# A change to a kernel

A Trainium2 kernel in raw Bass. Each change is traced through the code before it is run; then its result is given, and at the end why.

## The inputs

From the reference program:

~~~python
kernel_name = 'mk_seq_postln_d1_jaxref_r8_bd0da1'
_drawn_inputs = setup_inputs
def setup_inputs(seed: int=0):
    np.random.seed(seed)
    _w = jnp.asarray
    def _L0_attn_setup():
        import jax, jax.numpy as jnp
        import numpy as np
        B, T, D, H = (4, 256, 128, 16)
        HD = D // H
        EPS = 1e-05
        NEG = 10000000000.0
        key = jax.random.key(seed)
        k1, k2, k3 = jax.random.split(key, 3)
        return {'target': jax.random.normal(k1, (B, T, D), dtype=jnp.float32), 'w_qkv': jax.random.normal(k2, (D, 3 * D), dtype=jnp.float32) * 0.02, 'w_proj': jax.random.normal(k3, (D, D), dtype=jnp.float32) * (0.02 / np.sqrt(24.0)), 'b_proj': jnp.zeros((D,), dtype=jnp.float32), 'ln_gamma': jnp.ones((D,), dtype=jnp.float32), 'ln_beta': jnp.zeros((D,), dtype=jnp.float32)}
    _L0_attn_in = _L0_attn_setup()
    def _L0_ffn_setup():
        import jax, jax.numpy as jnp
        import numpy as np
        B, S, D, E, F = (2, 128, 128, 14, 256)
        key = jax.random.key(seed)
        k0, k1, k2, k3 = jax.random.split(key, 4)
        h = jax.random.normal(k0, (B, S, D), jnp.float32)
        gate_w = jax.random.normal(k1, (E, D), jnp.float32) * 0.02
        w1 = jax.random.normal(k2, (E, D, F), jnp.float32) * (1.0 / np.sqrt(D).astype(np.float32))
        b1 = jnp.zeros((E, F), jnp.float32)
        w2 = jax.random.normal(k3, (E, F, D), jnp.float32) * (1.0 / np.sqrt(F).astype(np.float32))
        b2 = jnp.zeros((E, D), jnp.float32)
        return {'h': h, 'gate_w': gate_w, 'w1': w1, 'b1': b1, 'w2': w2, 'b2': b2}
    _L0_ffn_in = _L0_ffn_setup()
    _d = {'L0_attn_target': _L0_attn_in['target'], 'L0_attn_w_qkv': _L0_attn_in['w_qkv'], 'L0_attn_w_proj': _L0_attn_in['w_proj'], 'L0_attn_b_proj': _L0_attn_in['b_proj'], 'L0_attn_ln_gamma': _L0_attn_in['ln_gamma'], 'L0_attn_ln_beta': _L0_attn_in['ln_beta'], 'L0_ffn_gate_w': _L0_ffn_in['gate_w'], 'L0_ffn_w1': _L0_ffn_in['w1'], 'L0_ffn_b1': _L0_ffn_in['b1'], 'L0_ffn_w2': _L0_ffn_in['w2'], 'L0_ffn_b2': _L0_ffn_in['b2']}
    _x0 = _d['L0_attn_target']
    _d['L0_attn_target'] = jax.random.normal(jax.random.fold_in(jax.random.key(seed), 1), (16, 256, 128), dtype=_x0.dtype)
    del _x0
    return _d
def setup_inputs(seed=0):
    import zlib
    import numpy as np
    out = dict(_drawn_inputs(seed))
    spreads = {'L0_attn_b_proj': (0.0, 0.1),
     'L0_attn_ln_gamma': (1.0, 0.2),
     'L0_attn_ln_beta': (0.0, 0.1),
     'L0_ffn_b1': (0.0, 0.349),
     'L0_ffn_b2': (0.0, 0.1)}
    factors = {'L0_attn_w_qkv': 8.0, 'L0_attn_w_proj': 8.0}
    for name, (base, spread) in spreads.items():
        noise = np.random.default_rng([zlib.crc32(name.encode()), seed]).standard_normal(out[name].shape)
        drawn = base * np.exp(spread * noise) if base else spread * noise
        out[name] = jnp.asarray(drawn.astype(out[name].dtype))
    for name, factor in factors.items():
        out[name] = (out[name] * factor).astype(out[name].dtype)
    return out
~~~

## The kernel

This version passes the check below. Parts that the changes do not touch are left out, as marked.

~~~python
from contextlib import ExitStack
import concourse.bass as bass
from concourse import mybir
F32 = mybir.dt.float32
BF16 = mybir.dt.bfloat16
U32 = mybir.dt.uint32
I32 = mybir.dt.int32
ALU = mybir.AluOpType
ACT = mybir.ActivationFunctionType
X = mybir.AxisListType.X
P = 128
H = 16
EPS = 1e-5
NEG = -1e30
def after(eng, sem, count):
    if not isinstance(count, int) or count > 0:
        eng.wait_ge(sem, count)
def transformer_layer(nc, x, w_qkv, w_proj, b_proj, ln_gamma, ln_beta, gate_w, w1, b1, w2, b2, out):
    B, T, D = x.shape
    E, _, F = w1.shape
    HD = D // H
    SCALE = float(HD) ** -0.5
    TT = T // P
    NT = B * TT
# ... lines 25 to 27 left out
    assert D == P and T == 2 * P and H * HD == P
    N = B * T
    REGION = N + P
# ... lines 31 to 36 stand in the diff
        return not isinstance(s, int) or 0 <= s < TILES
    sorted_rows = nc.dram_tensor("sorted_rows", (E * REGION + P, ROW), F32, kind="Internal").ap()
    results = nc.dram_tensor("results", (2 * N, D), F32, kind="Internal").ap()
    x_tiles = x.rearrange("b (i p) d -> b p i d", p=P)
    out_chunks = out.rearrange("(c b) (i p) d -> c p (b i) d", b=2, p=P)
    with ExitStack() as ctx:
        def sb(name, shape, dt=F32):
            return ctx.enter_context(nc.sbuf_tensor(name, shape, dt))
        def ps(name, shape, dt=F32):
            return ctx.enter_context(nc.psum_tensor(name, shape, dt))
        def sem(name):
            return ctx.enter_context(nc.semaphore(name))
# ... lines 49 to 63 left out
        bias2 = sb("bias2", [P, E * D])
        earlier = sb("earlier", [P, P], BF16)
        ones_bf = sb("ones_bf", [P, P], BF16)
        region_at = sb("region_at", [P, E])
# ... lines 68 to 74 stand in the diff
        part_h = sb("part_h", [P, 2, T], BF16)
        part_m = sb("part_m", [P, 2, T], BF16)
        part_l = sb("part_l", [P, 2, T], BF16)
# ... lines 78 to 104 left out
        x2_all = sb("x2_all", [P, B, TT * D])
# ... lines 106 to 113 left out
        seen = sb("seen", [P, E], BF16)
# ... lines 115 to 118 left out
        pad_row = sb("pad_row", [P, E], I32)
        rounded = sb("rounded", [P, E], I32)
        tiles_i = sb("tiles_i", [P, E], I32)
        tiles = sb("tiles", [P, E])
        ones_e = sb("ones_e", [P, E])
        tiles_end = sb("tiles_end", [P, E])
        ended = sb("ended", [P, E])
        skip = sb("skip", [P, E])
        skipped = sb("skipped", [P, E])
# ... lines 128 to 134 stand in the diff
        exp2 = sb("exp2", [P, NT])
        esum = sb("esum", [P, NT])
        wgt = sb("wgt", [P, NT, 2])
        rows = sb("rows", [P, XR, ROW])
# ... lines 139 to 149 stand in the diff
        rstd3 = sb("rstd3", [P, CH])
        S = [ps(f"S{i}", [P, 1024]) for i in range(2)]
        M = [ps(f"M{i}", [P, 512]) for i in range(2)]
        O = ps("O", [P, 512])
        G = ps("G", [P, 512])
        G_bf = G[:, :].bitcast(BF16)
# ... lines 156 to 214 left out
        numbered = sem("numbered")
        iotas = sem("iotas")
        chosen_done = sem("chosen_done")
        both_done = sem("both_done")
        seen_done = sem("seen_done")
# ... lines 220 to 223 left out
        scattered = [sem(f"scattered{i}") for i in range(3)]
        counts_ready = sem("counts_ready")
        table = sem("table")
# ... lines 227 to 233 stand in the diff
        rows_turned = sem("rows_turned")
        rows_copied = sem("rows_copied")
# ... lines 236 to 241 stand in the diff
        h_ready = sem("h_ready")
# ... lines 243 to 254 stand in the diff
                body(t, t % 3, t // 3)
            with eng.Fori(0, (LAST - FIRST) // 3) as i:
                for k in range(3):
                    body(i * 3 + (FIRST + k), (FIRST + k) % 3, i + (FIRST + k) // 3)
            for t in range(LAST, B + 5):
                body(t, t % 3, t // 3)
        def run_tiles(eng, body):
            for s in range(XR):
                body(s, s % XR, s // XR)
            with eng.Fori(0, TILES // XR - 1) as i:
                for k in range(XR):
# ... lines 266 to 271 stand in the diff
            if p % 2:
                M_UNITS.append((0, 2 * p - 2, 4))
# ... lines 274 to 278 left out
        def wait_apart(eng, sem, count, *more):
            if not isinstance(count, int):
                count = eng.to_reg(count)
            elif count <= 0:
                return
# ... lines 284 to 289 stand in the diff
            sp.dma_start(wqk_raw[:, :], w_qkv).then_inc(weights_in, 16)
            sp.dma_start(gate_raw[:, :], gate_w).then_inc(weights_in, 16)
            sp.dma_start(wproj[:, :], w_proj).then_inc(weights_in, 16)
            for to, row in ((bproj_all, b_proj), (gamma_all, ln_gamma), (beta_all, ln_beta)):
                sp.dma_start(to[:, :], row.rearrange("(o d) -> o d", o=1).broadcast_to([P, D])).then_inc(weights_in, 16)
            def body(t, r, lap):
                if on(t):
                    after(sp, xT_ready, t - 2)
                    sp.dma_start(xin[:, r], x_tiles[t]).then_inc(x_in[r], 16)
                if on(t - 2):
                    after(sp, residuals, 2 * (t - 4))
                    sp.dma_start(xres[:, (r - 2) % 3], x_tiles[t - 2]).then_inc(xres_in[(r - 2) % 3], 16)
                if on(t):
                    stepped = t + 1 if isinstance(t, int) else sp.to_reg(t + 1)
                    after(sp, s_ready, NP * (t - 2))
                    for done, parts in (
                        (h_split, ((q_stack, part_h, 0, (0, 1, 3)), (k_stack, part_h, 1, (0, 2, 4)))),
                        (m_split, ((q_stack, part_m, 0, (2, 5)), (k_stack, part_m, 1, (1, 5)))),
                        (l_split, ((q_stack, part_l, 0, (4,)), (k_stack, part_l, 1, (3,)))),
                    ):
                        sp.wait_ge(done, stepped)
                        if done is h_split and isinstance(t, int) and t == 0:
                            sp.wait_ge(consts_p, 3)
                        for stack, part, which, places in parts:
                            for n in places:
                                sp.dma_start(stack[HD * n:HD * n + HD, r], part[:, which]).then_inc(stacked, 16)
# ... lines 316 to 351 stand in the diff
            pool.memset(causal_neg[:, :], 0.0).then_inc(consts, 1)
            pool.memset(minus_half[:, :], -0.5).then_inc(consts, 1)
# ... lines 354 to 359 left out
            pool.memset(v_aug[:, :, :, :, HD:HD + 1], 1.0).then_inc(consts, 1)
            pool.wait_ge(consts, 7)
# ... lines 362 to 375 stand in the diff
                for u in range(NP):
                    s, n = s_unit(t, u)
                    if on(s):
                        wait_apart(pool, exp_done, NP * s + n + 1)
                        for at, step in ((0, T), (2 * T, P)):
                            diag = probs[:, n, at:at + 2 * step].rearrange("p (h q) -> p h q", h=2)[:, :, 0:P]
                            last = pool.affine_select(out=diag, in_=diag, compare_op=ALU.is_ge, fill=0.0, base=0,
                                                      pattern=[[0, 2], [1, P]], channel_multiplier=-1)
                        last.then_inc(masked, 1)
                    if u == 0 and on(t - 4):
                        pool.wait_ge(var_done, t - 3)
                        pool.tensor_tensor(rstd[:, :], var_eps[:, :], minus_half[:, 0:TT], ALU.pow).then_inc(rstd_done, 1)
                    if u == 1 and on(t - 4):
                        pool.wait_ge(yn_done, t - 3)
                        pool.tensor_tensor(yg[:, :, :], yn[:, :, :], gamma_all[:, None, :].broadcast_to([P, TT, D]),
                                           ALU.mult).then_inc(yg_done, 1)
                        pool.wait_ge(yg_done, t - 3)
                        pool.tensor_tensor(ys[:, :, :], yg[:, :, :], x_beta[:, :, :], ALU.add).then_inc(ys_done, 1)
                    if u == 3 and on(t):
                        after(pool, stacked, 16 * 12 * t)
                        pool.wait_ge(m_split, t + 1)
                        pool.tensor_tensor(part_l[:, :, :], rest[:, :, :], part_m[:, :, :], ALU.subtract).then_inc(l_split, 1)
                    if u == 3 and on(t - 4):
                        pool.wait_ge(var2_done, t - 3)
                        pool.tensor_tensor(rstd2[:, :], var_eps2[:, :], minus_half[:, 0:TT], ALU.pow).then_inc(rstd2_done, 1)
                    if u == 4 and on(t - 3):
                        pool.wait_ge(xres_in[r], 16 * lap)
                        after(pool, y_ready, t - 3)
                        xr = xres[:, (r - 3) % 3]
                        pool.tensor_tensor(x_bproj[:, :, :], xr, bproj_all[:, None, :].broadcast_to([P, TT, D]),
                                           ALU.add).then_inc(residuals, 1)
                        after(pool, ys_done, t - 3)
                        pool.tensor_tensor(x_beta[:, :, :], xr, beta_all[:, None, :].broadcast_to([P, TT, D]),
                                           ALU.add).then_inc(residuals, 1)
                    if u in (1, 3, 5, 6) and on(t - 5):
                        n = (1, 3, 5, 6).index(u)
# ... lines 412 to 417 stand in the diff
            def send(s, q, turn):
# ... lines 419 to 430 stand in the diff
            act.dma_start(by_expert[:, :, 0:F], w1.rearrange("e d f -> d e f")).then_inc(experts_in, 16)
            act.dma_start(layer2[:, :].rearrange("p (e c d) -> p e c d", e=E, c=FC),
# ... lines 433 to 436 left out
            act.dma_start(bias2[:, :], b2.rearrange("(o e) d -> o (e d)", o=1).broadcast_to([P, E * D])).then_inc(experts_in, 16)
            act.wait_ge(consts, 8)
            def body(t, r, lap):
                for u in range(NP):
                    s, n = s_unit(t, u)
                    if on(s):
                        act.wait_ge(s_ready, NP * s + n + 1)
                        after(act, pv_done, 4 * s - 4 + n // 2 + 1)
                        act.activation(probs[:, n], S[n % 2][:, 0:3 * T], ACT.Exp, scale=SCALE).then_inc(exp_done, 1)
                    if u == 1 and on(t):
                        act.wait_ge(xT_ready, t + 1)
                        act.copy(xT[:, r], G[:, 0:T]).then_inc(xT_copied, 1)
                    if u == 2 and on(t):
                        act.wait_ge(qk_ready, t + 1)
                        after(act, stacked, 16 * 12 * t)
                        act.copy(part_h[:, :, :], G[:, :].rearrange("p (w q) -> p w q", w=2)).then_inc(h_split, 1)
# ... lines 453 to 459 left out
                    if u == 3 and on(t):
                        act.wait_ge(v_ready, t + 1)
                        act.copy(v_aug[:, r, :, :, 0:HD],
                                 G[:, 0:T].rearrange("p (i h d) -> p i h d", i=TT, h=H)).then_inc(v_copied, 1)
                    if u == 5 and on(t - 4):
                        act.wait_ge(x2T_ready, t - 3)
                        act.copy(x2T[:, (r - 4) % 3], G[:, 0:T]).then_inc(x2T_copied, 1)
                        act.wait_ge(x2_done, t - 3)
                        act.copy(x2[:, (r - 4) % 3, 1, :, 0:D], x2[:, (r - 4) % 3, 0, :, 0:D]).then_inc(x2_twice, 1)
                    if u == 6 and on(t - 3):
                        act.wait_ge(on_turned, t - 2)
                        act.copy(heads_n_t[:, :], G[:, 0:T]).then_inc(on_copied, 1)
                    if u == 6 and on(t - 4):
                        act.copy(x2_all[:, t - 4].rearrange("p (i d) -> p i d", i=TT), x2[:, (r - 4) % 3, 0, :, 0:D]).then_inc(x2_kept, 1)
# ... lines 474 to 484 left out
            def layers(s, q, turn):
                if is_tile(s):
                    act.wait_ge(rows_turned, s + 1)
                    after(act, h_ready, 2 * s - 2)
                    act.copy(rows_t[:, q % 2], (G, O)[q % 2][:, 0:P]).then_inc(rows_copied, 1)
                if is_tile(s - 1):
                    after(act, layer2_done, s - 2)
                    for f in range(FC):
                        act.wait_ge(h_ready, FC * (s - 1) + f + 1)
# ... lines 494 to 505 stand in the diff
            dve.memset(k_stack[SHIFT:P, :], 1.0).then_inc(consts_p, 1)
            dve.memset(ones_bf[:, :], 1.0).then_inc(numbered, 1)
            dve.memset(ones_e[:, :], 1.0).then_inc(numbered, 1)
            dve.memset(seen[:, :], 0.0).then_inc(seen_done, 1)
# ... lines 510 to 515 stand in the diff
            dve.wait_ge(iotas, 4)
            dve.tensor_copy(tile_no[:, :], tile_no_i[:, :]).then_inc(numbered, 1)
            dve.wait_ge(gate_turned, 1)
            dve.tensor_copy(gate_t[:, :], G[:, 0:E]).then_inc(consts_v, 1)
            def body(t, r, lap):
                for u in range(NP):
                    if u == 0 and on(t - 5):
                        dve.wait_ge(rank_ready, t - 4)
                        dve.tensor_tensor(row_of[:, :, :], G[:, 0:TT * E].rearrange("p (i e) -> p i e", i=TT),
                                          region_at[:, None, :].broadcast_to([P, TT, E]), ALU.add).then_inc(rank_read, 1)
                        dve.tensor_tensor(seen[:, :], seen[:, :], both[:, 0], ALU.add).then_inc(row_done, 1)
                        dve.wait_ge(rank_read, t - 4)
                        for i in range(TT):
                            dve.tensor_tensor(row_chosen[:, 2 * i:2 * i + 2], chosen[:, i],
                                              row_of[:, i, None, :].broadcast_to([P, 2, E]), ALU.mult).then_inc(row_done, 1)
                        dve.wait_ge(row_done, (TT + 2) * (t - 5) + TT + 1)
                        dve.tensor_reduce(row_f[:, :], row_chosen[:, :, :], X, ALU.add).then_inc(row_done, 1)
                        dve.tensor_tensor(seen[:, :], seen[:, :], both[:, 1], ALU.add).then_inc(seen_done, 1)
# ... lines 534 to 539 stand in the diff
                            dve.bn_stats(stats[:, i], y[:, i]).then_inc(stats_done, 1)
                        for i in range(TT):
# ... lines 542 to 544 left out
                        dve.tensor_scalar(var_eps[:, :], moments[:, :, 1], EPS, None, ALU.add).then_inc(var_done, 1)
                    if u < NM // 2 and on(t - 1):
                        for i in (2 * u, 2 * u + 1):
                            half, h0, nh = M_UNITS[i]
# ... lines 549 to 551 left out
                            dve.tensor_reduce(row_max[:, (r - 1) % 3, h0:h0 + nh, half],
                                              M[i % 2][:, :].rearrange("p (h k) -> p h k", h=nh), X, ALU.max).then_inc(m_reduced, 1)
# ... lines 554 to 564 left out
                    if u == 2 and on(t - 4):
                        dve.wait_ge(ys_done, t - 3)
                        for i in range(TT):
                            dve.bn_stats(stats2[:, i], ys[:, i]).then_inc(stats2_done, 1)
# ... lines 569 to 572 left out
                        dve.tensor_scalar(var_eps2[:, :], moments2[:, :, 1], EPS, None, ALU.add).then_inc(var2_done, 1)
# ... lines 574 to 592 left out
                    if u == 6 and on(t - 1):
# ... lines 594 to 598 left out
                        dve.scalar_tensor_tensor(out=shift[:, b, 1], in0=row_max[:, b], scalar=-1.0, in1=shift[:, b, 0],
                                                 op0=ALU.mult, op1=ALU.subtract).then_inc(shift_made, 1)
                    if u == 7 and on(t - 4):
# ... lines 602 to 604 left out
                        dve.tensor_copy(logits[:, (r - 4) % 3], G[:, T:T + TT * E].rearrange("p (i e) -> p i e", i=TT)).then_inc(logits_done, 1)
# ... lines 606 to 615 left out
                        for k in range(2):
                            dve.tensor_tensor(chosen[:, :, k], top_i_f[:, :, k, None].broadcast_to([P, TT, E]),
                                              expert_no[:, None, :].broadcast_to([P, TT, E]), ALU.is_equal).then_inc(chosen_done, 1)
                        dve.wait_ge(chosen_done, 2 * (t - 3))
                        dve.tensor_tensor(both[:, :, :], chosen[:, :, 0], chosen[:, :, 1], ALU.add).then_inc(both_done, 1)
                    if u == 7 and on(t - 3):
# ... lines 622 to 624 left out
                        dve.tensor_tensor(y[:, :, :], G[:, 0:T].rearrange("p (i d) -> p i d", i=TT), x_bproj[:, :, :],
                                          ALU.add).then_inc(y_ready, 1)
            run(dve, body)
            dve.wait_ge(top_kept, 2 * B)
# ... lines 629 to 631 left out
            dve.tensor_scalar(esum[:, :], exp2[:, :], 1.0, None, ALU.add).then_inc(wt, 1)
            dve.wait_ge(wt, 1)
# ... lines 634 to 641 stand in the diff
            wait_apart(dve, table, 2)
# ... lines 643 to 649 stand in the diff
            dve.tensor_tensor(skipped[:, :], ended[:, :], skip[:, :], ALU.mult).then_inc(table, 1)
            dve.tensor_reduce(n_ended[:, :], ended[:, :], X, ALU.add).then_inc(table, 1)
            dve.wait_ge(table, 8)
# ... lines 653 to 707 stand in the diff
            pe.wait_ge(weights_in, 96)
            pe.transpose(G[:, 0:E], gate_raw[:, :], ident[0:E, 0:E]).then_inc(gate_turned, 1)
            pe.wait_ge(consts_v, 2)
            def scores(t, r, s, n):
                after(pe, exp_done, NP * s + n - 1)
# ... lines 713 to 724 left out
            def maxima(t, r, i):
                half, h0, nh = M_UNITS[i]
# ... lines 727 to 738 left out
            def values(t, r, s, k):
# ... lines 740 to 745 left out
                at = (k % 2) * T
# ... lines 747 to 756 left out
            def body(t, r, lap):
                for u in range(NP):
# ... lines 759 to 761 left out
                    if u == 0 and on(t - 5):
                        pe.wait_ge(both_done, t - 4)
                        pe.wait_ge(seen_done, t - 4)
                        if on(t - 4):
                            pe.wait_ge(y_ready, t - 3)
                        for i in range(TT):
                            rank = G[:, i * E:i * E + E]
                            pe.matmul(rank, earlier[:, :], both[:, i], start=True, stop=False, skip_group_check=True)
                            for j in range(i):
                                pe.matmul(rank, ones_bf[:, :], both[:, j], start=False, stop=False, skip_group_check=True)
                            last = pe.matmul(rank, ones_bf[:, :], seen[:, :], start=False, stop=True, skip_group_check=True)
# ... lines 773 to 778 stand in the diff
                        elif on(t - 2):
                            pe.wait_ge(shift_copied, t - 1)
# ... lines 781 to 783 left out
                        for i in range(TT):
                            last = pe.transpose(G[:, i * P:i * P + P], xin[:, r, i], ident[:, :])
# ... lines 786 to 803 left out
                    if u in (4, 5) and on(t - 3):
# ... lines 805 to 810 left out
                        after(pe, o_normed, 2 * (t - 3) + i)
                        for k in range(4):
                            last = pe.transpose(G[:, k * P:k * P + P], heads_t[:, k, i * P:i * P + P], ident[:, :])
# ... lines 814 to 819 stand in the diff
                            pe.wait_ge(y_ready, t - 3)
                        for i in range(TT):
                            last = pe.transpose(G[:, i * P:i * P + P], x2[:, (r - 4) % 3, 0, i, 0:D], ident[:, :])
                        last.then_inc(x2T_ready, 1)
                    if u == 6 and on(t - 4):
                        pe.wait_ge(x2T_copied, t - 3)
                        for i in range(TT):
                            last = pe.matmul(G[:, T + i * E:T + i * E + E], x2T[:, (r - 4) % 3, i * P:i * P + P], gate_t[:, :],
# ... lines 828 to 854 left out
            run(pe, body)
            pe.wait_ge(seen_done, B + 1)
            pe.wait_ge(rank_read, B)
            pe.matmul(G[:, 0:E], ones_bf[:, :], seen[:, :], start=True, stop=True).then_inc(counts_ready, 1)
            pe.wait_ge(tile_f_done, 2)
# ... lines 860 to 870 stand in the diff
                    after(pe, rows_copied, s - 1)
                    pe.transpose((G, O)[q % 2][:, 0:P], rows[:, q, 0:D], ident[:, :]).then_inc(rows_turned, 1)
                if is_tile(s - 1):
                    pe.wait_ge(rows_copied, s)
                    pe.wait_ge(layer_now, s)
                    after(pe, gelu_done, FC * (s - 2))
                    for f in range(FC):
# ... lines 878 to 884 stand in the diff
                        last = pe.matmul(M[q % 2][:, 0:D], hT[:, q % 2, f], layer2[:, bass.ds(e * F + f * P, D)],
                                         start=(f == 0), stop=(f == FC - 1))
# ... lines 887 to 890 left out
_OUTS = [((16, 256, 128), 'float32')]
def kernel(**inputs):
# ... lines 893 to 907 left out
    got = tuple(r.results[0][f"out_{i}_dram"] for i in range(len(_OUTS)))
    return got[0]
~~~

## The check

Each version is built for the chip and then run in the instruction-level simulator with its race detector on. The run must end, and the outputs must be finite and agree with the reference within bounds. A version can fail by a data race, a semaphore race, a deadlock, NaN or inf, wrong values, a read of memory that it has not written, or a refusal by the build. The simulator fills memory that was never written with NaN and refuses most reads of bytes that still belong to an earlier tile.

## Change 1, to the kernel above

~~~diff
--- before.py
+++ after.py
@@ -31,6 +31,11 @@
     ROW = D + 1
     XR = 6
     TILES = -(-(2 * N // P + E - 1) // XR) * XR
+    PADS = TT + 1
+    EXPERT_BITS = 4
+    BLOCK_BITS = 10
+    assert E <= 1 << EXPERT_BITS and EXPERT_BITS * XR <= 24
+    assert REGION % P == 0 and E * (REGION // P) < 1 << BLOCK_BITS and XR % 2 == 0
     def on(s):
         return not isinstance(s, int) or 0 <= s < B
     def is_tile(s):
@@ -68,7 +73,9 @@
         tile_no = sb("tile_no", [P, 1])
         tile_no_i = sb("tile_no_i", [P, 1], I32)
         place = sb("place", [P, B, TT, 2], U32)
-        pad = sb("pad", [P, ROW])
+        pad = sb("pad", [P, PADS, ROW])
+        expert_unit = sb("expert_unit", [1, XR])
+        block_unit = sb("block_unit", [1, 2])
         xin = sb("xin", [P, 3, TT, D])
         xres = sb("xres", [P, 3, TT, D])
         xT = sb("xT", [P, 3, T])
@@ -128,7 +135,12 @@
         n_ended = sb("n_ended", [P, 1])
         n_skipped = sb("n_skipped", [P, 1])
         tile_f = sb("tile_f", [P, 2])
-        tile_i = sb("tile_i", [1, 2, P], I32)
+        expert_part = sb("expert_part", [1, TILES])
+        block_part = sb("block_part", [1, TILES])
+        expert_sum = sb("expert_sum", [1, TILES // XR])
+        block_sum = sb("block_sum", [1, TILES // 2])
+        expert_word = sb("expert_word", [1, TILES // XR], I32)
+        block_word = sb("block_word", [1, TILES // 2], I32)
         CH = 2 * TT
         NCH = NT // CH
         diff = sb("diff", [P, NT])
@@ -139,11 +151,13 @@
         rows_t = sb("rows_t", [P, 2, P])
         now1 = sb("now1", [P, 3, F + FC])
         hT = sb("hT", [P, 2, FC, P])
-        y_rows = sb("y_rows", [P, XR, D])
+        y_rows = sb("y_rows", [P, XR, ROW])
         late = q_stack[:, :, :, :].rearrange("p r h q -> p (r h q)").bitcast(F32)
         got = late[:, 0:4 * CH * D].rearrange("p (c k i d) -> p c k i d", c=2, k=2, d=D)
-        first, acc, summed, clipped, x3, fin = (
-            late[:, (4 + n) * CH * D:(5 + n) * CH * D].rearrange("p (i d) -> p i d", d=D) for n in range(6))
+        first, acc, clipped = (
+            late[:, (4 + n) * CH * D:(5 + n) * CH * D].rearrange("p (i d) -> p i d", d=D) for n in range(3))
+        x3, fin = (late[:, (7 + 2 * n) * CH * D:(9 + 2 * n) * CH * D].rearrange("p (c i d) -> p c i d", c=2, d=D)
+                   for n in range(2))
         stats3 = sb("stats3", [P, CH, 6])
         moments3 = sb("moments3", [P, CH, 2])
         var_eps3 = sb("var_eps3", [P, CH])
@@ -227,7 +241,9 @@
         pad_rows_done = sem("pad_rows_done")
         tile_f_done = sem("tile_f_done")
         tile_turned = sem("tile_turned")
-        tile_i_done = sem("tile_i_done")
+        tile_parts = sem("tile_parts")
+        tile_sums = sem("tile_sums")
+        words_done = sem("words_done")
         padded = sem("padded")
         rows_in = [sem(f"rows_in{i}") for i in range(XR)]
         sent = [sem(f"sent{i}") for i in range(XR)]
@@ -236,6 +252,11 @@
         layer_now = sem("layer_now")
         got_in = [sem(f"got_in{i}") for i in range(2)]
         first_done = sem("first_done")
+        acc_done = sem("acc_done")
+        clipped_done = sem("clipped_done")
+        x3_done = sem("x3_done")
+        stats3_done = sem("stats3_done")
+        ids_copied = sem("ids_copied")
         diff_done = sem("diff_done")
         exp2_done = sem("exp2_done")
         wt = sem("wt")
@@ -243,12 +264,11 @@
         gelu_done = sem("gelu_done")
         y_biased = sem("y_biased")
         layer2_done = sem("layer2_done")
-        moe = sem("moe")
         moe_aggr = sem("moe_aggr")
         moe_var = sem("moe_var")
         moe_rstd = sem("moe_rstd")
         fin_done = sem("fin_done")
-        out_sent = sem("out_sent")
+        out_sent = [sem(f"out_sent{i}") for i in range(2)]
         FIRST, LAST = 5, 5 + (B - 5) // 3 * 3
         def run(eng, body):
             for t in range(FIRST):
@@ -266,6 +286,18 @@
                     body(i * XR + (XR + k), k, i + 1)
             for s in range(TILES, TILES + 2):
                 body(s, s % XR, s // XR)
+        def run_chunks(eng, load, add_up, finish):
+            def body(c, half):
+                for stage, lag in ((load, 0), (add_up, 1), (finish, 2)):
+                    if stage and (not isinstance(c, int) or 0 <= c - lag < NCH):
+                        stage(c - lag, (half - lag) % 2)
+            for c in range(2):
+                body(c, c)
+            with eng.Fori(0, NCH // 2 - 1) as i:
+                for half in range(2):
+                    body(i * 2 + (2 + half), half)
+            for c in range(NCH, NCH + 2):
+                body(c, c % 2)
         M_UNITS = []
         for p in range(NP):
             M_UNITS.append((1, 2 * p, 2))
@@ -284,6 +316,10 @@
             eng.wait_ge(weights_in, 96)
             for s in (sem, *more):
                 eng.wait_ge(s, count)
+        def experts_of(eng, turn):
+            return eng.value_load(expert_word[0:1, bass.ds(turn, 1)], min_val=0, max_val=(1 << EXPERT_BITS * XR) - 1)
+        def expert(word, q):
+            return ((word >> EXPERT_BITS * q) & ((1 << EXPERT_BITS) - 1)).with_bounds(min_val=0, max_val=E - 1)
         block = ctx.enter_context(nc.Block())
         @block.sync
         def _(sp):
@@ -316,36 +352,36 @@
                 if on(t - 1):
                     sp.wait_ge(shift_copied, t)
                     sp.dma_start(q_stack[SHIFT:SHIFT + 2, (r - 1) % 3], shift_t[:, (r - 1) % 3]).then_inc(shifted, 16)
+                if isinstance(t, int) and t == B + 3:
+                    sp.dma_start(sorted_rows[bass.ds(E * REGION, P)], pad[:, 0]).then_inc(padded, 16)
+                    sp.wait_ge(pad_rows_done, 1)
+                    for e in range(E):
+                        at = sp.value_load(pad_row[0:1, e:e + 1], min_val=0, max_val=E * REGION - PADS * P)
+                        sp.dma_start(sorted_rows[bass.ds(at, PADS * P)].rearrange("(p j) d -> p j d", j=PADS),
+                                     pad[:, :, :]).then_inc(padded, 16)
+            sp.wait_ge(iotas, 6)
             run(sp, body)
-            sp.wait_ge(iotas, 6)
-            sp.dma_start(sorted_rows[bass.ds(E * REGION, P)], pad[:, :]).then_inc(padded, 16)
-            sp.wait_ge(pad_rows_done, 1)
-            with sp.Fori(0, E) as e:
-                at = sp.value_load(pad_row[0:1, bass.ds(e, 1)], min_val=0, max_val=E * REGION)
-                sp.dma_start(sorted_rows[bass.ds(at, P)], pad[:, :]).then_inc(padded, 16)
-            sp.wait_ge(tile_i_done, 1)
-            sp.wait_ge(padded, 16 * (E + 1))
             for i in range(3):
                 sp.wait_ge(scattered[i], 16 * 2 * TT * len(range(i, B, 3)))
+            sp.wait_ge(words_done, 2)
+            blocks = [0]
             def load_rows(s, q, turn):
                 if is_tile(s):
-                    at = sp.value_load(tile_i[0:1, 1, bass.ds(s, 1)], min_val=0, max_val=E * REGION)
-                    after(sp, sent[q], 16 * turn)
-                    sp.dma_start(rows[:, q], sorted_rows[bass.ds(at, P)]).then_inc(rows_in[q], 16)
+                    if q % 2 == 0:
+                        blocks[0] = sp.value_load(block_word[0:1, bass.ds(turn * (XR // 2) + q // 2, 1)], min_val=0,
+                                                  max_val=(1 << 2 * BLOCK_BITS) - 1)
+                    n = (blocks[0] >> BLOCK_BITS * (q % 2)) & ((1 << BLOCK_BITS) - 1)
+                    n = n.with_bounds(min_val=0, max_val=E * (REGION // P))
+                    after(sp, rows_turned, s - XR + 1)
+                    after(sp, ids_copied, s - XR + 1)
+                    sp.dma_start(rows[:, q], sorted_rows[bass.ds(n * P, P)]).then_inc(rows_in[q], 16)
             run_tiles(sp, load_rows)
-            for q in range(XR):
-                sp.wait_ge(sent[q], 16 * (TILES // XR))
-            by_chunk = results.rearrange("(k c i p) d -> c k p i d", k=2, p=P, i=CH)
-            for c in range(NCH):
-                after(sp, moe, 5 * (c - 2) + 1)
-                for k in range(2):
-                    sp.dma_start(got[:, c % 2, k], by_chunk[c, k]).then_inc(got_in[c % 2], 16)
-                if c > 0:
-                    sp.wait_ge(fin_done, c)
-                    sp.dma_start(out_chunks[c - 1], fin[:, :, :]).then_inc(out_sent, 16)
-            sp.wait_ge(fin_done, NCH)
-            sp.dma_start(out_chunks[NCH - 1], fin[:, :, :]).then_inc(out_sent, 16)
-            sp.wait_ge(out_sent, 16 * NCH)
+            def store(c, half):
+                sp.wait_ge(fin_done, c + 1)
+                sp.dma_start(out_chunks[c], fin[:, half]).then_inc(out_sent[half], 16)
+            run_chunks(sp, None, None, store)
+            for half in range(2):
+                sp.wait_ge(out_sent[half], 16 * (NCH // 2))
         @block.gpsimd
         def _(pool):
             pool.memset(ident[:, :], 0.0).then_inc(consts, 1)
@@ -362,14 +398,14 @@
             pool.tensor_copy(ident_bf[:, :], ident[:, :]).then_inc(consts, 1)
             pool.memset(k_stack[0:SHIFT, :, :, :].rearrange("p r h q -> p (r h q)").bitcast(U32), 0).then_inc(consts_p, 1)
             pool.memset(earlier[:, :], 1.0).then_inc(iotas, 1)
-            pool.memset(pad[:, :], 0.0).then_inc(iotas, 1)
+            pool.memset(pad[:, :, :], 0.0).then_inc(iotas, 1)
             pool.iota(place[:, :, :, :].rearrange("p b i k -> p (b i) k"), pattern=[[P, NT], [N, 2]], base=0,
                       channel_multiplier=1).then_inc(iotas, 1)
             pool.iota(tile_no_i[:, :], pattern=[[0, 1]], base=0, channel_multiplier=1).then_inc(iotas, 1)
             pool.wait_ge(iotas, 4)
             pool.affine_select(out=earlier[:, :], in_=earlier[:, :], compare_op=ALU.is_gt, fill=0.0, base=0,
                                pattern=[[1, P]], channel_multiplier=-1).then_inc(iotas, 1)
-            pool.memset(pad[:, D:ROW].bitcast(U32), 2 * N).then_inc(iotas, 1)
+            pool.memset(pad[:, :, D:ROW].bitcast(U32), 2 * N).then_inc(iotas, 1)
             pool.wait_ge(consts_p, 3)
             pool.wait_ge(weights_in, 96)
             def body(t, r, lap):
@@ -412,6 +448,8 @@
                         q = (r - 5) % 3
                         if n == 0:
                             wait_apart(pool, placed, t - 4, x2_twice, row_ready)
+                            if isinstance(t, int) and t == B + 4:
+                                pool.wait_ge(padded, 16 * (E + 1))
                         pool.indirect_dma_start(sorted_rows, bass.IndirectOffsetOnAxis(
                             ap=row_no[:, q * 2 * TT + n:q * 2 * TT + n + 1], axis=0), x2[:, q, n % 2, n // 2], None).then_inc(scattered[q], 16)
             run(pool, body)
@@ -419,12 +457,18 @@
                 if is_tile(s - 2):
                     q = (q - 2) % XR
                     wait_apart(pool, y_biased, s - 1)
-                    pool.indirect_dma_start(results, bass.IndirectOffsetOnAxis(ap=rows[:, q, D:ROW].bitcast(U32), axis=0),
-                                            y_rows[:, q], None, bounds_check=2 * N - 1, oob_is_err=False).then_inc(sent[q], 16)
+                    pool.indirect_dma_start(results, bass.IndirectOffsetOnAxis(ap=y_rows[:, q, D:ROW].bitcast(U32), axis=0),
+                                            y_rows[:, q, 0:D], None, bounds_check=2 * N - 1, oob_is_err=False).then_inc(sent[q], 16)
             run_tiles(pool, send)
-            for c in range(NCH):
+            def add_up(c, half):
+                pool.wait_ge(clipped_done, c + 1)
+                after(pool, fin_done, c - 1)
+                pool.tensor_tensor(x3[:, half], clipped[:, :, :],
+                                   x2_all[:, bass.ts(c, 2), :].rearrange("p b (i d) -> p (b i) d", d=D), ALU.add).then_inc(x3_done, 1)
+            def finish(c, half):
                 pool.wait_ge(moe_var, c + 1)
                 pool.tensor_tensor(rstd3[:, :], var_eps3[:, :], minus_half[:, :], ALU.pow).then_inc(moe_rstd, 1)
+            run_chunks(pool, None, add_up, finish)
         @block.scalar
         def _(act):
             by_expert = layer1[:, :].rearrange("p (e n) -> p e n", e=E)
@@ -494,12 +538,14 @@
                         act.activation(hT[:, (q - 1) % 2, f], hidden[(q - 1) % 2 * FC + f], ACT.Gelu,
                                        bias=now1[:, (q - 1) % 3, F + f:F + f + 1]).then_inc(gelu_done, 1)
             run_tiles(act, layers)
-            for c in range(NCH):
-                act.wait_ge(got_in[c % 2], 32 * (c // 2 + 1))
-                after(act, moe, 5 * (c - 1) + 1)
-                for i in range(CH):
-                    last = act.activation(first[:, i], got[:, c % 2, 0, i], ACT.Copy, scale=wgt[:, CH * c + i, 0:1])
-                last.then_inc(first_done, 1)
+            for q in range(XR):
+                act.wait_ge(sent[q], 16 * (TILES // XR))
+            by_chunk = results.rearrange("(k c i p) d -> c k p i d", k=2, p=P, i=CH)
+            def load(c, half):
+                after(act, acc_done, c - 1)
+                for k in range(2):
+                    act.dma_start(got[:, half, k], by_chunk[c, k]).then_inc(got_in[half], 16)
+            run_chunks(act, load, None, None)
         @block.vector
         def _(dve):
             dve.memset(q_stack[:, :, :, :].rearrange("p r h q -> p (r h q)").bitcast(U32), 0).then_inc(consts_p, 1)
@@ -510,6 +556,10 @@
             for e in range(E):
                 dve.memset(expert_no[:, e:e + 1], float(e)).then_inc(numbered, 1)
                 dve.memset(region_at[:, e:e + 1], float(e * REGION)).then_inc(numbered, 1)
+            for q in range(XR):
+                dve.memset(expert_unit[:, q:q + 1], float(1 << EXPERT_BITS * q)).then_inc(numbered, 1)
+            for q in range(2):
+                dve.memset(block_unit[:, q:q + 1], float(1 << BLOCK_BITS * q)).then_inc(numbered, 1)
             dve.wait_ge(weights_in, 96)
             dve.tensor_copy(wqk[:, :, :].rearrange("p w (d h) -> p w d h", d=HD),
                             wqk_raw[:, 0:2 * D].rearrange("p (w h d) -> p w d h", w=2, h=H)).then_inc(consts_v, 1)
@@ -534,6 +584,9 @@
                         wait_apart(dve, row_done, (TT + 2) * (t - 4))
                         q = (r - 5) % 3
                         dve.tensor_copy(row_no[:, q * 2 * TT:(q + 1) * 2 * TT], row_f[:, :]).then_inc(row_ready, 1)
+                    if u == 1 and isinstance(t, int) and t == B + 3:
+                        dve.wait_ge(counts_ready, 1)
+                        dve.tensor_tensor(pad_row[:, :], G[:, 0:E], region_at[:, :], ALU.add).then_inc(pad_rows_done, 1)
                     if u == 0 and on(t - 4):
                         dve.wait_ge(y_ready, t - 3)
                         for i in range(TT):
@@ -634,8 +687,7 @@
             dve.reciprocal(wgt[:, :, 0], esum[:, :]).then_inc(wt, 1)
             dve.wait_ge(wt, 2)
             dve.tensor_tensor(wgt[:, :, 1], wgt[:, :, 0], exp2[:, :], ALU.mult).then_inc(wt, 1)
-            dve.wait_ge(counts_ready, 1)
-            dve.tensor_tensor(pad_row[:, :], G[:, 0:E], region_at[:, :], ALU.add).then_inc(pad_rows_done, 1)
+            dve.wait_ge(counts_ready, 2)
             dve.tensor_scalar(rounded[:, :], G[:, 0:E], float(P - 1), None, ALU.add).then_inc(table, 1)
             dve.wait_ge(table, 1)
             dve.tensor_scalar(tiles_i[:, :], rounded[:, :], P.bit_length() - 1, None, ALU.arith_shift_right).then_inc(table, 1)
@@ -643,7 +695,7 @@
             dve.tensor_copy(tiles[:, :], tiles_i[:, :]).then_inc(table, 1)
             dve.wait_ge(table, 3)
             dve.tensor_tensor_scan(tiles_end[:, :], ones_e[:, :], tiles[:, :], 0.0, ALU.mult, ALU.add).then_inc(table, 1)
-            dve.tensor_scalar(skip[:, :], tiles[:, :], -float(P), float(REGION), ALU.mult, ALU.add).then_inc(table, 1)
+            dve.tensor_scalar(skip[:, :], tiles[:, :], -1.0, float(REGION // P), ALU.mult, ALU.add).then_inc(table, 1)
             dve.wait_ge(table, 5)
             dve.tensor_scalar(ended[:, :], tiles_end[:, :], tile_no[:, 0:1], None, ALU.is_le).then_inc(table, 1)
             dve.wait_ge(table, 6)
@@ -653,55 +705,78 @@
             dve.tensor_reduce(n_skipped[:, :], skipped[:, :], X, ALU.add).then_inc(table, 1)
             dve.tensor_scalar(tile_f[:, 0:1], n_ended[:, :], float(E - 1), None, ALU.min).then_inc(tile_f_done, 1)
             dve.wait_ge(table, 9)
-            dve.scalar_tensor_tensor(out=tile_f[:, 1:2], in0=tile_no[:, :], scalar=float(P), in1=n_skipped[:, :],
-                                     op0=ALU.mult, op1=ALU.add).then_inc(tile_f_done, 1)
+            dve.tensor_tensor(tile_f[:, 1:2], tile_no[:, :], n_skipped[:, :], ALU.add).then_inc(tile_f_done, 1)
             dve.wait_ge(tile_turned, 1)
-            dve.tensor_scalar(tile_i[:, :, :], G[0:1, 0:2 * P].rearrange("p (w t) -> p w t", w=2), float(E * REGION), None,
-                              ALU.min).then_inc(tile_i_done, 1)
-            dve.wait_ge(tile_i_done, 1)
+            dve.tensor_tensor(expert_part[:, :].rearrange("p (i q) -> p i q", q=XR),
+                              G[0:1, 0:TILES].rearrange("p (i q) -> p i q", q=XR),
+                              expert_unit[:, None, :].broadcast_to([1, TILES // XR, XR]), ALU.mult).then_inc(tile_parts, 1)
+            dve.scalar_tensor_tensor(out=block_part[:, :].rearrange("p (i q) -> p i q", q=2),
+                                     in0=G[0:1, P:P + TILES].rearrange("p (i q) -> p i q", q=2), scalar=float(E * (REGION // P)),
+                                     in1=block_unit[:, None, :].broadcast_to([1, TILES // 2, 2]),
+                                     op0=ALU.min, op1=ALU.mult).then_inc(tile_parts, 1)
+            dve.wait_ge(tile_parts, 2)
+            dve.tensor_reduce(expert_sum[:, :], expert_part[:, :].rearrange("p (i q) -> p i q", q=XR), X, ALU.add).then_inc(tile_sums, 1)
+            dve.tensor_reduce(block_sum[:, :], block_part[:, :].rearrange("p (i q) -> p i q", q=2), X, ALU.add).then_inc(tile_sums, 1)
+            dve.wait_ge(tile_sums, 2)
+            dve.tensor_copy(expert_word[:, :], expert_sum[:, :]).then_inc(words_done, 1)
+            dve.tensor_copy(block_word[:, :], block_sum[:, :]).then_inc(words_done, 1)
+            dve.wait_ge(words_done, 2)
             dve.wait_ge(experts_in, 80)
+            word = [0, 0]
             def layers(s, q, turn):
                 if is_tile(s):
-                    e = dve.value_load(tile_i[0:1, 0, bass.ds(s, 1)], min_val=0, max_val=E - 1)
+                    if q == 0:
+                        if not isinstance(s, int) or s > 0:
+                            word[0] = experts_of(dve, turn - 1)
+                        word[1] = experts_of(dve, turn)
+                    e = expert(word[1], q)
                     after(dve, gelu_done, FC * (s - 2))
                     dve.tensor_copy(now1[:, q % 3], layer1[:, bass.ds(e * (F + FC), F + FC)]).then_inc(layer_now, 1)
                 if is_tile(s - 2):
-                    e = dve.value_load(tile_i[0:1, 0, bass.ds(s - 2, 1)], min_val=0, max_val=E - 1)
+                    if q == 0 and not is_tile(s):
+                        word[0] = experts_of(dve, turn - 1)
+                    e = expert(word[0 if q < 2 else 1], (q - 2) % XR)
+                    before = turn - (1 if q < 2 else 0)
+                    slot = (q - 2) % XR
+                    after(dve, sent[slot], 16 * before)
+                    dve.tensor_copy(y_rows[:, slot, D:ROW].bitcast(U32), rows[:, slot, D:ROW].bitcast(U32)).then_inc(ids_copied, 1)
                     dve.wait_ge(layer2_done, s - 1)
-                    before = turn - (1 if q < 2 else 0)
-                    after(dve, sent[(q - 2) % XR], 16 * before)
-                    dve.tensor_tensor(y_rows[:, (q - 2) % XR], M[q % 2][:, 0:D], bias2[:, bass.ds(e * D, D)],
+                    dve.tensor_tensor(y_rows[:, slot, 0:D], M[q % 2][:, 0:D], bias2[:, bass.ds(e * D, D)],
                                       ALU.add).then_inc(y_biased, 1)
             run_tiles(dve, layers)
-            for c in range(NCH):
+            def add_up(c, half):
+                x2c = x2_all[:, bass.ts(c, 2), :].rearrange("p b (i d) -> p (b i) d", d=D)
+                dve.wait_ge(got_in[half], 16 * (c - half) + 32)
+                for i in range(CH):
+                    last = dve.scalar_tensor_tensor(out=first[:, i], in0=got[:, half, 0, i], scalar=wgt[:, CH * c + i, 0:1],
+                                                    in1=x2c[:, i], op0=ALU.mult, op1=ALU.add)
+                last.then_inc(first_done, 1)
                 dve.wait_ge(first_done, c + 1)
-                x2c = x2_all[:, 2 * c:2 * c + 2, :].rearrange("p b (i d) -> p (b i) d", d=D)
                 for i in range(CH):
-                    last = dve.scalar_tensor_tensor(out=acc[:, i], in0=got[:, c % 2, 1, i], scalar=wgt[:, CH * c + i, 1:2],
+                    last = dve.scalar_tensor_tensor(out=acc[:, i], in0=got[:, half, 1, i], scalar=wgt[:, CH * c + i, 1:2],
                                                     in1=first[:, i], op0=ALU.mult, op1=ALU.add)
-                last.then_inc(moe, 1)
-                dve.wait_ge(moe, 5 * c + 1)
-                dve.tensor_tensor(summed[:, :, :], acc[:, :, :], x2c, ALU.add).then_inc(moe, 1)
-                dve.wait_ge(moe, 5 * c + 2)
-                dve.tensor_scalar(clipped[:, :, :], summed[:, :, :], 100.0, -100.0, ALU.min, ALU.max).then_inc(moe, 1)
-                dve.wait_ge(moe, 5 * c + 3)
-                dve.tensor_tensor(x3[:, :, :], clipped[:, :, :], x2c, ALU.add).then_inc(moe, 1)
-                dve.wait_ge(moe, 5 * c + 4)
+                last.then_inc(acc_done, 1)
+                dve.wait_ge(acc_done, c + 1)
+                after(dve, x3_done, c)
+                dve.tensor_scalar(clipped[:, :, :], acc[:, :, :], 100.0, -100.0, ALU.min, ALU.max).then_inc(clipped_done, 1)
+            def finish(c, half):
+                dve.wait_ge(x3_done, c + 1)
                 for i in range(CH):
-                    last = dve.bn_stats(stats3[:, i], x3[:, i])
-                last.then_inc(moe, 1)
-                dve.wait_ge(moe, 5 * c + 5)
+                    last = dve.bn_stats(stats3[:, i], x3[:, half, i])
+                last.then_inc(stats3_done, 1)
+                wait_apart(dve, stats3_done, c + 1)
                 for i in range(CH):
                     last = dve.bn_aggr(moments3[:, i], stats3[:, i])
                 last.then_inc(moe_aggr, 1)
                 dve.wait_ge(moe_aggr, c + 1)
                 dve.tensor_scalar(var_eps3[:, :], moments3[:, :, 1], EPS, None, ALU.add).then_inc(moe_var, 1)
                 dve.wait_ge(moe_rstd, c + 1)
-                after(dve, out_sent, 16 * c)
+                after(dve, out_sent[half], 8 * (c - half))
                 for i in range(CH):
-                    last = dve.tensor_scalar(fin[:, i], x3[:, i], moments3[:, i, 0:1], rstd3[:, i:i + 1],
+                    last = dve.tensor_scalar(fin[:, half, i], x3[:, half, i], moments3[:, i, 0:1], rstd3[:, i:i + 1],
                                              ALU.subtract, ALU.mult)
                 last.then_inc(fin_done, 1)
+            run_chunks(dve, None, add_up, finish)
         @block.tensor
         def _(pe):
             pe.wait_ge(consts, 8)
@@ -773,6 +848,9 @@
                         last.then_inc(rank_ready, 1)
                     if u == 1 and on(t - 5):
                         pe.wait_ge(rank_read, t - 4)
+                    if u == 1 and isinstance(t, int) and t == B + 3:
+                        pe.wait_ge(seen_done, B)
+                        pe.matmul(G[:, 0:E], ones_bf[:, :], seen[:, :], start=True, stop=True).then_inc(counts_ready, 1)
                     if u == 1 and on(t):
                         if on(t - 4):
                             pe.wait_ge(y_ready, t - 3)
@@ -814,6 +892,8 @@
                         last.then_inc(o_turned, 1)
                     if u == 5 and on(t - 4):
                         pe.wait_ge(x2_done, t - 3)
+                        if isinstance(t, int) and t == B + 3:
+                            pe.wait_ge(pad_rows_done, 1)
                         if on(t - 3):
                             pe.wait_ge(o_normed, 2 * (t - 2))
                         else:
@@ -860,11 +940,12 @@
             for w in range(2):
                 last = pe.transpose(G[0:1, w * P:w * P + P], tile_f[:, w:w + 1], ident[:, :])
             last.then_inc(tile_turned, 1)
-            pe.wait_ge(tile_i_done, 1)
+            pe.wait_ge(words_done, 2)
             pe.wait_ge(experts_in, 80)
             pe.wait_ge(o_copied, 2 * B)
             pe.wait_ge(exp_done, NP * B)
             pe.wait_ge(m_reduced, NM * B)
+            word = [0]
             def layers(s, q, turn):
                 if is_tile(s):
                     pe.wait_ge(rows_in[q], 16 * (turn + 1))
@@ -878,7 +959,9 @@
                         pe.matmul(hidden[(q - 1) % 2 * FC + f], now1[:, (q - 1) % 3, f * P:f * P + P], rows_t[:, (q - 1) % 2],
                                   start=True, stop=True).then_inc(h_ready, 1)
                 if is_tile(s - 2):
-                    e = pe.value_load(tile_i[0:1, 0, bass.ds(s - 2, 1)], min_val=0, max_val=E - 1)
+                    if q in (0, 2):
+                        word[0] = experts_of(pe, turn - (1 if q < 2 else 0))
+                    e = expert(word[0], (q - 2) % XR)
                     pe.wait_ge(gelu_done, FC * (s - 1))
                     after(pe, y_biased, s - 3)
                     for f in range(FC):
~~~

### Trace

1. Hunks in order.
- Constants PADS=3, EXPERT_BITS=4, BLOCK_BITS=10.
- `pad` widened to [P,3,129]; `expert_unit`, `block_unit` added.
- `tile_i` replaced by packed `expert_word` [1,13] and `block_word` [1,39].
- `y_rows` widened to ROW; the tail buffers in `late` are re-cut.
- New semaphores, and `out_sent` becomes a pair; `run_chunks` turns the tail into a loop.
- sp: padding moves into `run` at t=B+3; `load_rows` waits on `rows_turned` and `ids_copied` instead of `sent`; sp now stores only.
- Pool: waits `padded`, sends ids from `y_rows`, computes x3.
- act: loads `got`.
- dve: early `pad_row`, packing, id copy, tail.
- pe: early count matmul, packed experts.

2. Early padding: does it cover what the last batch adds? With B=16, at t=19 pe waits `pe.wait_ge(seen_done, B)`. dve gives one increment at start and one per batch, so 16 means batches 0..14 are counted. Batch 15 adds at most 256 rows to an expert. The pad covers 3*128=384 rows from c, and the final count plus 127 is at most c+383. The largest c is 3840, and 3840+384=4224=REGION, so no region is overrun. Batch 15 overlaps pad rows, but Pool at t=20 has `pool.wait_ge(padded, 16 * (E + 1))` before its scatter: 15 DMAs, 240. sp reads after the full `scattered` counts, hence after the pads.

3. Can that stage deadlock? sp at t=19 waits `pad_rows_done`; dve at u=1 waits `counts_ready`; pe at u=1 waits dve's u=0 increment for batch 14. pe overwrites G at u=5 only after `pad_rows_done`. The chain has no cycle. The iota wait moved before sp's run, and Pool makes those six increments before it needs sp's weights.

4. Packing. TILES=78. Each expert group has six 4-bit values, below 2^24; two block numbers of at most 462 give at most 462+462*1024, also below 2^24. The Trainium skill's VectorE page calls fp32 arithmetic exact below that. Block s + Σ(33 - tiles) is the old row divided by 128, capped at 462, the spare pad block. Each multiply has one PSUM tensor input. The unit memsets add to `numbered`; any wait on it sits in left-out lines, but pe's `consts_v` wait, followed by dve's waits on pe's products, orders dve's early writes before these reads.

5. sp reuse of rows: tile s in slot q waits `rows_turned` and `ids_copied` at s-5, meaning tile s-6 has been transposed and its ids copied. For s=6 both are 1. Block indices end at 12*3+2=38. The overwrite side closes.

6. The other direction: who orders the id copy after the row load? The new read is `dve.tensor_copy(y_rows[:, slot, D:ROW].bitcast(U32), rows[:, slot, D:ROW].bitcast(U32))`, and dve nowhere waits on `rows_in`. It stands before `dve.wait_ge(layer2_done, s - 1)`, so that wait cannot protect this tile. A remaining candidate is `after(dve, gelu_done, FC * (s - 2))`, FC=2.

7. Middle trip, s=10, tile 8. The wait is gelu_done >= 16, so tiles 0..7 are through gelu. act runs tile 7's gelu in body 8, after its copy that waits `rows_turned >= 9`. pe's ninth transpose followed `pe.wait_ge(rows_in[q], ...)` for tile 8. The load is therefore ordered by transitivity. Last trips: at s=78 there is no gelu wait, but at s=77 dve passed layer2_done >= 76; pe's layers body waits for the rows of tile 77 before that second layer. Tiles 76 and 77 are covered.

8. First trips. s=0: experts are read, `gelu_done` count is -4, so `after` emits nothing, and now1 is copied. s=1: count -2, nothing. s=2: count 0, and `if not isinstance(count, int) or count > 0` again emits nothing. Then the second branch runs for tile 0: q=2, slot=0, word index 0, `before = turn - 1 if q < 2 else 0` gives 0, so `after(dve, sent[slot], 0)` emits nothing as well. The id copy of `rows[:, 0, 128:129]` is issued with no wait.

9. Does an earlier wait order it? Before `run_tiles`, dve has `words_done` 2 and `experts_in` 80. `words_done` is dve's own product and releases sp, which only then reads `block_word` and issues `sp.dma_start(rows[:, q], ...)` for tile 0. So the load starts after the event dve also waits for, and its completion increments only `rows_in[0]`. From there pe's transpose, act's copy and the gelus follow, none of which dve has awaited. At s=3 the gelu_done wait is 2, which covers tile 1. Exactly tile 0 is exposed.

10. Timing makes it more than formal. dve has three 258-column copies to do; the DMA page of the Trainium skill gives a fixed cost of about 2 µs per DMA. The copy can read row ids before they land. In the old code the scatter read ids from `rows` on Pool after `y_biased`, hence after pe's work on that tile; the new copy lost that chain.

11. Tail, briefly. `late` needs 11*512=5632 of 6144 floats. got_in: c=0 waits 32, c=2 waits 64, c=3 half 1 waits 64; load c waits acc_done c-1, freeing its half. out_sent at c=2 and c=3 needs 16; each ends at 64. Pool's add_up(c) waits fin_done c-1, whose rstd Pool has already made, so nothing cycles. `wgt[:, CH * c + i, 0:1]` becomes a scalar pointer at a register offset; the Trainium skill does not say whether VectorE admits that, so a refusal stays a small possibility.

12. Weighing: the certain fault is the unordered pair on `rows[:, 0, D:ROW]`, sp's load DMA writing and dve's id copy reading at s=2. It exists on every schedule. Stale ids and lost rows would be its consequences, met after the race itself. The forecast is that the race detector reports a data race on the first tile.

Verdict before the run: it fails with a data race (chance of passing: 6 in 100).

### Result

The version read memory that it had not written, or went out of bounds.

~~~text
RuntimeError: Attempt to read data for sbuf tensor rows (id: 100) accessed memory that's uninitialized
~~~

## Trying a fix

Steps 8 and 9 found this: the uninitialized read of `rows` is the id copy of tile 0, unordered after its load. The copy needs that load's completion; moving the existing `layer2_done` wait above it supplies this for every tile through pe's `rows_in` wait, without another semaphore.

~~~diff
--- before.py
+++ after.py
@@ -740,6 +740,6 @@
                     slot = (q - 2) % XR
                     after(dve, sent[slot], 16 * before)
+                    dve.wait_ge(layer2_done, s - 1)
                     dve.tensor_copy(y_rows[:, slot, D:ROW].bitcast(U32), rows[:, slot, D:ROW].bitcast(U32)).then_inc(ids_copied, 1)
-                    dve.wait_ge(layer2_done, s - 1)
                     dve.tensor_tensor(y_rows[:, slot, 0:D], M[q % 2][:, 0:D], bias2[:, bass.ds(e * D, D)],
                                       ALU.add).then_inc(y_biased, 1)
~~~

At s=2 the count is `layer2_done` >= 1, which follows pe's wait on `rows_in[0]` for tile 0; later tiles follow alike. The copy now comes later, but the load of tile s needs only tile s-6 copied, and pe finishes layer 2 of that tile having needed rows up to s-4, so no cycle forms. Semaphore totals and space are unchanged. What remains is a fault in the rebuilt tail that the first stop hid. Chance of passing: 86 in 100.

The patched version passed the check.

The run confirms that the earlier wait ends the uninitialized read; the patched version was not run on a chip. It cures the fault by real order. "needs only tile s-6 copied" is false: sp also waits for `rows_turned`. The line that raises `layer2_done` is left out, so its place after the second layer's matmuls is inferred. The fault in the rebuilt tail that the try names as remaining did not appear in the run. The id copy, hence slot reuse, can no longer precede layer 2; a wait on `rows_in[slot]` would keep that overlap.

## Why change 1 failed

The rule is that a read must be ordered after the load's completion, here by its full completion count, awaited by its own engine or reached through a chain that it awaits; a wait placed after the read orders nothing for it. The Trainium skill's DMA page says that only the full completion increment shows that all data has landed. Before the change the ids were read by Pool's scatter, after `y_biased` and so after pe's wait for the rows. A chip could be harmed (not run): if the copy reads before the load lands, garbage ids could steer or drop tile 0's scatter.

The trace in hindsight. Steps 6 to 10 reach the right instruction, trip and missing wait; the forecast still failed at step 12, which says lost rows would be "met after the race itself". Nothing in the code puts a race report before the memory check, and that was never argued. Step 10 speaks, rightly, of ids read "before they land", and step 9 had shown that the exposed tile is exactly tile 0, the first use of slot 0. No printed line writes `rows` before that load, so the read meets unwritten memory rather than the "Stale ids" of step 12. The check's own list of failures, which includes a read of unwritten memory, pointed to that outcome. Step 8 misquotes `before = turn - (1 if q < 2 else 0)`, though its value at s=2 is 0 as stated; its "word index 0" holds only for `expert_word`, since the list entry used there is `word[1]`.

Step 11's doubt about `wgt[:, CH * c + i, 0:1]` as a scalar at a register offset is settled for this check: the failing version reached a run, and the patched version keeps that line and passes. The recounts hold: 4224, 462, 240, 64 and 5632.

To carry over. When a read moves to an engine that does not wait on the load's semaphore, evaluate its waits at every trip, and with care at the first ones, where counts of zero or less emit nothing; if the slot has never been written by then, the check may stop at an uninitialized read and report no race.
